# A change to a kernel

A Trainium2 kernel in raw Bass. Each change is traced through the code before it is run; then its result is given, and at the end why.

## The inputs

From the reference program:

~~~python
kernel_name = 'mk_decoder_postln_d2_seqx_r4_061b62'
~~~

The reference program's inputs, by name, type and shape:

~~~text
x: float32 [8, 256, 256]
ctx_1024: float32 [8, 256, 256]
L0_attn_norm1_w: float32 [256]
L0_attn_norm1_b: float32 [256]
L0_attn_wq: float32 [256, 256]
L0_attn_bq: float32 [256]
L0_attn_wk: float32 [256, 256]
L0_attn_bk: float32 [256]
L0_attn_wv: float32 [256, 256]
L0_attn_bv: float32 [256]
L0_attn_wg: float32 [256, 256]
L0_attn_bg: float32 [256]
L0_attn_wo: float32 [256, 256]
L0_attn_bo: float32 [256]
L0_attn_gn_w: float32 [256]
L0_attn_gn_b: float32 [256]
L0_attn_norm2_w: float32 [256]
L0_attn_norm2_b: float32 [256]
L0_attn_w_in: float32 [256, 1364]
L0_attn_b_in: float32 [1364]
L0_attn_w_out: float32 [682, 256]
L0_attn_b_out: float32 [256]
L0_xattn_w_q: float32 [256, 256]
L0_xattn_b_q: float32 [256]
L0_xattn_w_k: float32 [256, 256]
L0_xattn_b_k: float32 [256]
L0_xattn_w_v: float32 [256, 256]
L0_xattn_b_v: float32 [256]
L0_xattn_w_o: float32 [256, 256]
L0_xattn_b_o: float32 [256]
L0_ffn_W_r: float32 [256, 256]
L0_ffn_W_k: float32 [256, 256]
L0_ffn_W_v: float32 [256, 256]
L0_ffn_mu_r: float32 [256]
L0_ffn_mu_k: float32 [256]
L1_attn_W_qkv: float32 [256, 768]
L1_attn_b_qkv: float32 [768]
L1_attn_W_out: float32 [256, 256]
L1_attn_b_out: float32 [256]
L1_attn_rel_emb_k: float32 [129, 16]
L1_attn_rel_emb_v: float32 [129, 16]
L1_xattn_igate_w: float32 [4, 768]
L1_xattn_igate_b: float32 [4]
L1_xattn_fgate_w: float32 [4, 768]
L1_xattn_fgate_b: float32 [4]
L1_xattn_out_w: float32 [256]
L1_ffn_w_q: float32 [256, 2048]
L1_ffn_bn_gamma: float32 [2048]
L1_ffn_bn_beta: float32 [2048]
L1_ffn_keys: float32 [8, 64, 2, 128]
L1_ffn_down_embed: float32 [4096, 256]
L1_ffn_up_embed: float32 [4096, 256]
~~~

## The kernel

This version passes the check below. Parts that the changes do not touch are left out, as marked.

~~~python
import math
from contextlib import ExitStack
import concourse.bass as bass
from concourse import mybir
import numpy as np
P = 128
BATCHES = 8
SEQ = 256
D = 256
DC = D // P
TT = SEQ // P
HEADS = 16
HD = D // HEADS
GROUPS = 4
# ... lines 15 to 63 left out
def turn(pe, dst, src, ident):
    for t in range(TT):
        for c in range(DC):
            last = pe.transpose(dst[:, c, t * P:t * P + P], src[:, t, c * P:c * P + P], ident[:])
    return last
def project(pe, dst, wt, src):
    for c in range(DC):
        last = pe.matmul(dst, wt[:, c], src[:, c, :], start=c == 0, stop=c == DC - 1)
    return last
def by_token(pe, dst, src, wt):
    for t in range(TT):
        for c in range(DC):
            last = pe.matmul(dst[:, t, :], src[:, c, t * P:t * P + P], wt[:, c, :],
# ... lines 77 to 93 left out
def retention_layer(nc, mem, bank, ident, room, ident_in, x_in, x_out, w, nb):
# ... lines 95 to 101 left out
    XS = 4
    UNITS = GROUPS * nb
# ... lines 104 to 149 left out
    STEPS = range(-3, UNITS + 10)
    def unit(k):
        return k if 0 <= k < UNITS else None
# ... lines 153 to 573 left out
    def scores_read(engine):
        engine.wait_ge(s_mm, 4 * UNITS)
    def far_taken(engine):
        engine.wait_ge(far_ready, 4 * UNITS)
    def sums_taken(engine):
        engine.wait_ge(rU_ready, UNITS)
# ... lines 580 to 587 left out
def cross_attention_layer(nc, mem, bank, ident, room, before, x_out, w, nb):
# ... lines 589 to 594 left out
    XS = 5
    RING = 6
    UNITS = GROUPS * nb
# ... lines 598 to 604 left out
    xin, cT, xT = sb("xin", [XS, TT, D]), sb("cT", [2, DC, SEQ]), room(12288, 2, DC, SEQ)
# ... lines 606 to 629 left out
    STEPS = range(-4, UNITS + 10)
    def unit(k):
        return k if 0 <= k < UNITS else None
# ... lines 633 to 707 left out
    def scalar(act):
# ... lines 709 to 717 left out
        for s in STEPS:
# ... lines 719 to 724 left out
            if (b := x_turn_of(s)) is not None:
# ... lines 726 to 728 left out
                nc.scalar.activation(xT[:, b % 2], tiles(work), ACT.Copy).then_inc(xT_ready, 1)
# ... lines 730 to 805 left out
    def tensor(pe):
# ... lines 807 to 828 left out
        def second(U):
            b = U // GROUPS
            pe.wait_ge(nmx_placed[b % 2], GROUPS * 16 * (b // 2 + 1))
            for t in range(TT):
                for r in range(4):
# ... lines 834 to 836 left out
                    if t == 0 and r >= 2:
                        pe.wait_ge(max_taken, min(4 * (U + 5) + r - 1, 4 * UNITS))
# ... lines 839 to 886 left out
        def project_q(b, m):
# ... lines 888 to 890 left out
            for g in range(DC):
                last = project(pe, tiles(work)[:, g], wq[:, :, g * P:g * P + P], xT[:, b % 2])
# ... lines 893 to 949 left out
    def sums_taken(engine):
        engine.wait_ge(oU_ready, UNITS)
    return programs, dict(take_x=take_x, held=XS, give_x=give_x, ring_taken=ring_taken, work_taken=work_taken,
                          sums_taken=sums_taken)
def channel_mix_layer(nc, mem, bank, ident, before, x_out, w, nb):
    XS = 4
    UNITS = GROUPS * nb
# ... lines 957 to 1087 left out
    def tensor(pe):
        yield
        for s in STEPS:
            if (b := batch(s)) is not None:
# ... lines 1092 to 1094 left out
                if b == 0:
                    before["ring_taken"](pe, UNITS)
# ... lines 1097 to 1106 left out
            if (b := batch(s + 2)) is not None:
                pe.wait_ge(x_loaded[b % XS], 16 * (b // XS + 1))
                if b < 2:
                    before["ring_taken"](pe, UNITS - 1)
# ... lines 1111 to 1122 left out
def relative_attention_layer(nc, mem, bank, ident, room, yout, ident_in, x_in, x_out, w, nb):
# ... lines 1124 to 1134 left out
    UNITS = GROUPS * nb
# ... lines 1136 to 1144 left out
    XS = 6
    xin, xT = sb("xin", [XS, TT, D]), sb("xT", [2, DC, SEQ])
# ... lines 1147 to 1175 left out
    STEPS = range(-5, UNITS + 7)
    def unit(k):
        return k if 0 <= k < UNITS else None
# ... lines 1179 to 1276 left out
    def scalar(act, beside):
# ... lines 1278 to 1294 left out
        for s in STEPS:
            if (b := x_turn_of(s - 1)) is not None:
# ... lines 1297 to 1299 left out
                nc.scalar.activation(xT[:, b % 2], tiles(bank[0]), ACT.Copy).then_inc(xT_ready, 1)
# ... lines 1301 to 1439 left out
    def tensor(pe, beside):
# ... lines 1441 to 1449 left out
        def scores(U, s):
# ... lines 1451 to 1465 left out
            last_table = min(U + 1, UNITS - 1)
# ... lines 1467 to 1540 left out
        def all_read(s):
            if (n := min(s + 4, UNITS)) >= 1:
                pe.wait_ge(qr_act, 2 * n)
                pe.wait_ge(qr_dve, 2 * n)
            if (n := min(s + 2, UNITS)) >= 1:
                pe.wait_ge(summed_ready, 4 * n)
        for s in STEPS:
# ... lines 1548 to 1574 left out
            if (b := project_of(s)) is not None:
# ... lines 1576 to 1579 left out
                for k, wt, done in ((0, wq, q_mm), (1, wk, k_mm)):
                    for g in range(DC):
                        last = project(pe, tiles(bank[k])[:, g], wt[:, :, g * P:g * P + P], xT[:, b % 2])
# ... lines 1583 to 1585 left out
                by_token(pe, tiles(bank[2]), xT[:, b % 2], wv).then_inc(v_mm, 1)
# ... lines 1587 to 1604 left out
    def table_saved(engine):
        for k in range(2):
            engine.wait_ge(qr_saved[k], 16 * (UNITS // 2))
    def bias_read(engine):
        engine.wait_ge(summed_ready, 4 * UNITS)
    def probs_taken(engine, k):
        engine.wait_ge((pT_act, pT_dve)[k], 2 * UNITS)
    def dist_taken(engine):
        engine.wait_ge(wT_act, UNITS)
    def turned_read(engine):
        engine.wait_ge(values_mm, UNITS)
# ... lines 1616 to 1618 left out
def mlstm_layer(nc, front, bank, ident, room, before, later, x_out, w, nb):
    NH, DH = 4, 64
    HP = NH // 2
    R = NH * nb
    HW = DH + 1
    UNITS = HP * nb
# ... lines 1625 to 1643 left out
    xT = room(8192, nb, DC, SEQ)
# ... lines 1645 to 1675 left out
    percol_mm, percol_ready, d_mm, decay_ready = (sem("percol_mm"), sem("percol_ready"), sem("d_mm"),
                                                  sem("decay_ready"))
# ... lines 1678 to 1684 left out
    STEPS = range(-1, UNITS + 6)
    def unit(k):
        return k if 0 <= k < UNITS else None
# ... lines 1688 to 1701 left out
    def d_bank(U, k):
        return bank[HP * (U % 2) + k]
# ... lines 1704 to 1810 left out
    def scalar(act, beside):
        yield
        def keep_x(b):
            act.wait_ge(turned, b + 1)
            nc.scalar.activation(xT[:, b], tiles(turn_bank(b)), ACT.Copy).then_inc(xT_act, 1)
# ... lines 1816 to 1841 left out
        for s in STEPS:
            if (U := unit(s + 1)) is not None:
# ... lines 1844 to 1847 left out
                for k in range(HP):
                    row = NH * b + HP * pair + k
                    for t, cut in enumerate((slice(0, 256), slice(256, SPAN))):
                        last = nc.scalar.activation(decay[:, U % 2, k, cut], d_bank(U, k)[:, cut], ACT.Exp,
                                                    bias=percol[:, 0, t, row:row + 1])
                last.then_inc(decay_ready, 1)
# ... lines 1854 to 1866 left out
    def vector(dve, beside):
        dve.wait_ge(gates_loaded, 16 * len(gate_loads))
        def keep_x(b):
            dve.wait_ge(turned, b + 1)
            dve.tensor_copy(xT[:, b], tiles(turn_bank(b))).then_inc(xT_dve, 1)
# ... lines 1872 to 1908 left out
        for s in STEPS:
            if (U := unit(s)) is not None:
                dve.wait_ge(decay_ready, U + 1)
# ... lines 1912 to 1959 left out
    def tensor(pe, beside):
# ... lines 1961 to 1965 left out
                else:
                    pe.wait_ge(x_loaded[0], 16 * (nb - 3))
                x = xin[:, b]
            else:
                x = before["result"](pe, b)
            if b < 2:
                before["probs_taken"](pe, b)
            else:
                pe.wait_ge((xT_act, xT_dve)[b % 2], b // 2)
            turn(pe, tiles(turn_bank(b)), x, ident).then_inc(turned, 1)
        def add_lines(wide, b, src, first, last):
            at = GW * (b % 4)
            for k in range(DC):
                done = pe.matmul(bank[6][at:at + GW, SEQ:2 * SEQ], wide[:, k, b // 4], src[:, k],
                                 start=first and k == 0, stop=last and k == DC - 1)
            return done
        def lines_of_context(b):
            if b == 0:
                pe.wait_ge(consts, 1)
                before["dist_taken"](pe)
                pe.wait_ge(c_loaded, 16 * nb)
            add_lines(w_c, b, cT[:, b], b < 4, False)
        def lines_of_x(b):
            pe.wait_ge((xT_act, xT_dve)[b % 2], b // 2 + 1)
            done = add_lines(w_x, b, xT[:, b], False, b >= 4)
            if b == nb - 1:
                done.then_inc(lines_mm, 1)
        for k in range(FRONT):
            for b in ((0, 1), (2,), (3,), (4, 5), (), (), ())[k]:
                turn_x(b)
            for b in ((), (), (), (0, 1, 2), (3, 4, 5), (6, 7), ())[k]:
                lines_of_context(b)
            if k == 5:
                turn_x(nb - 2)
            for b in ((), (), (), (), (), (0, 1, 2, 3, 4, 5), (6,))[k]:
                lines_of_x(b)
            yield
        turn_x(nb - 1)
        lines_of_x(nb - 1)
        pe.wait_ge(gates_loaded, 16 * len(gate_loads))
        pe.wait_ge(lines_ready, 1)
        pe.matmul(bank[6][:, 0:SEQ], select[:], lines[:], start=True, stop=True).then_inc(gates_mm, 1)
        def products(U):
            b, pair = U // HP, U % HP
            if U >= 1:
                pe.wait_ge(c_ready, U)
            for t in range(TT):
                for k in range(HP):
                    at = slice(k * DH, k * DH + DH)
                    last = pe.matmul(qk_bank(k)[:, 256 * t:256 * t + 256 - P * t],
                                     cT[at, b, pair, t * P:t * P + P], xT[at, b, pair, t * P:SEQ],
                                     start=True, stop=True)
            last.then_inc(qk_mm, 1)
        def distances(U):
            b, pair = U // HP, U % HP
            if U >= 2:
                pe.wait_ge(decay_ready, U - 1)
            for k in range(HP):
                pe.matmul(d_bank(U, k)[:, 0:SPAN], minus[:, NH * b + HP * pair + k], m_parts[:],
                          start=True, stop=False)
                behind = d_bank(U, k)[:].rearrange("p (t s) -> p t s", t=TT)[:, :, 0:P]
                last = pe.matmul(behind, ident16[:], mask16[:], start=False, stop=True)
            last.then_inc(d_mm, 1)
        def outputs(U):
            b, pair = U // HP, U % HP
            pe.wait_ge(c_ready, U + 1)
            if U == 0:
                pe.wait_ge(v_loaded, 16 * TT * nb)
                pe.wait_ge(v_ones, 1)
                pe.wait_ge(percol_ready, 1)
            if b >= 1:
                pe.wait_ge(hn_part, b)
            for k in range(HP):
                h = HP * pair + k
                pe.matmul(h_bank(0)[:, h], c[:, U % 2, k, 0:P], v[:, b, 0, h], start=True, stop=True)
                pe.matmul(h_bank(1)[:, h], c[:, U % 2, k, P:256], v[:, b, 0, h], start=True, stop=False)
                last = pe.matmul(h_bank(1)[:, h], c[:, U % 2, k, 256:SPAN], v[:, b, 1, h], start=False, stop=True)
            last.then_inc(h_mm, 1)
        def columns(kind, row):
            for t in range(TT):
# ... lines 2046 to 2059 stand in the diff
            if (U := unit(s)) is not None and U >= 1:
                products(U)
            if (U := unit(s + 1)) is not None:
                if U == 9:
                    later["centre_taken"](pe)
                distances(U)
# ... lines 2066 to 2072 stand in the diff
        sp.wait_ge(stored[b % 2], 16 * (b // 2 + 1))
        sp.dma_start(to, batch_of(x_out, b)).then_inc(done, 16)
    def result(engine, b):
        engine.wait_ge(y_ready, b + 1)
        return yout[:, b % 2]
    def finished(engine):
        for k in range(2):
            engine.wait_ge(stored[k], 16 * (nb // 2))
    def decays_made(engine, units=UNITS):
        engine.wait_ge(decay_ready, units)
    def outputs_read(engine):
        engine.wait_ge(hn_part, nb)
    yield dict(sync=sync, gpsimd=gpsimd, scalar=scalar, vector=vector, tensor=tensor), dict(
        give_x=give_x, result=result, finished=finished, decays_made=decays_made, outputs_read=outputs_read)
def later_layers(nc, mem, bank, ident_in, x_in, x_mids, x_out, w_first, w_second, w_third, nb):
    ident = mem.enter_context(nc.sbuf_tensor("later_ident", [P, P], F32))
    FRONT_STEP = GROUPS * nb
    openings = dict(sync=(FRONT_STEP - 14, *range(FRONT_STEP - 11, FRONT_STEP - 11 + nb), FRONT_STEP - 2,
                          FRONT_STEP - 1), gpsimd=range(FRONT_STEP - 13, FRONT_STEP - 12 + nb),
                    scalar=(FRONT_STEP - 1,), vector=(FRONT_STEP - 1,), tensor=(FRONT_STEP - 1,))
    of_rel, of_mls, of_peer = {}, {}, {}
    with ExitStack() as middle:
        shared = middle.enter_context(nc.sbuf_tensor("later_shared", [P, 13312], F32))
        yout = middle.enter_context(nc.sbuf_tensor("rel_yout", [P, 2, TT, D], F32))
        def room(at, *shape):
            return shaped(shared[:, at:at + math.prod(shape)], shape)
        parts = mlstm_layer(nc, middle, bank, ident, room, of_rel, of_peer, x_mids[1], w_second, nb)
        next(parts)
        with ExitStack() as early:
            first, waits = relative_attention_layer(nc, early, bank, ident, room, yout, ident_in, x_in, x_mids[0],
                                                    w_first, nb)
        of_rel.update(waits)
        second, waits = next(parts)
        of_mls.update(waits)
        parts = peer_layer(nc, mem, bank, ident, of_mls, x_mids[1], x_out, w_third, nb)
        next(parts)
    third, waits = next(parts)
    of_peer.update(waits)
    def chained(name, engine):
        last = third[name](engine)
        def beside_mls(s):
            next(last)
        steps = second[name](engine, beside_mls)
        def beside(s):
            if s in openings[name] or s >= FRONT_STEP:
                next(steps)
        first[name](engine, beside)
        for _ in steps:
            pass
        for _ in last:
            pass
    with nc.Block() as block:
        @block.sync
        def _(sp):
            chained("sync", sp)
        @block.gpsimd
        def _(pool):
            chained("gpsimd", pool)
        @block.scalar
        def _(act):
            chained("scalar", act)
        @block.vector
        def _(dve):
            chained("vector", dve)
        @block.tensor
        def _(pe):
            chained("tensor", pe)
def peer_layer(nc, mem, bank, ident, before, x_in, x_out, w, nb):
    PH, NK, TOP = 8, 64, 8
    BLOCKS = 2 * PH
    COLS = 32
    TOKENS = nb * SEQ
    CH = 32
    PICKS = PH * TOP
    XW = D + 1
    XS = 3
    SLOTS = 16
    TILES = TT * nb
    LEAD = 12
    NSLOT = 2
# ... lines 2153 to 2170 left out
    xT, xcT = sb("xT", [2, DC, SEQ]), sb("xcT", [DC, SEQ])
# ... lines 2172 to 2298 left out
    def scalar(act):
        def keep_turned(m):
# ... lines 2301 to 2307 left out
            nc.scalar.activation(xT[:, m % 2], tiles(bank[2]), ACT.Copy).then_inc(xT_ready, 1)
# ... lines 2309 to 2504 left out
    def tensor(pe):
# ... lines 2506 to 2573 left out
        def go_down(d):
# ... lines 2575 to 2583 left out
            for e in range(2):
                last = project(pe, tiles(bank[3 + k % 2])[:, e], down[:, :, 2 * k + e, :], xT[:, m % 2])
# ... lines 2586 to 2680 left out
    both = np.stack([padded(w_in[:, :HID], HC * P), padded(w_in[:, HID:], HC * P)], 1)
# ... lines 2682 to 2774 left out
    ident = mem.enter_context(nc.sbuf_tensor("first_ident", [P, P], F32))
# ... lines 2776 to 2820 left out
        bank = [banks.enter_context(nc.psum_tensor(f"bank{k}", [P, 512], F32)) for k in range(8)]
# ... lines 2822 to 2851 left out
~~~

## The check

Each version is built for the chip and then run in the instruction-level simulator with its race detector on. The run must end, and the outputs must be finite and agree with the reference within bounds. A version can fail by a data race, a semaphore race, a deadlock, NaN or inf, wrong values, a read of memory that it has not written, or a refusal by the build. The simulator fills memory that was never written with NaN and refuses most reads of bytes that still belong to an earlier tile. The race detector takes semaphore waits and drains, with what follows from them, as order. Queue order serves between TensorE's matmuls and transposes, except in the row-tile case below; on another engine it does not order a compute instruction's write after an earlier compute instruction's read, whatever the distance. It also counts as data races, when nothing orders them, two engines on one PSUM bank and 32-partition quadrant, reads included; two matmuls from different row tiles of one tiling mode into one bank and quadrant; and two Pool instructions in which different Q7 cores both read or both write the same 16 partitions, the cores being counted from each operand's start partition. A wait on an engine's compute instruction covers its earlier compute instructions. Most reads of SBUF or PSUM bytes last written under another tensor's name are refused, padding included.

## Change 1, to the kernel above

~~~diff
--- before.py
+++ after.py
@@ -2046,14 +2046,17 @@
                 at = (kind * TT + t) * R
                 last = pe.transpose(bank[6][:, at:at + R], row[0:R, t * P:t * P + P], ident[0:R, 0:R])
             last.then_inc(percol_mm, 1)
-        def keep_going(n):
+        def keep_more(s):
+            pe.wait_ge(decay_ready, s + 1)
+            pe.matmul(d_bank(s, 0)[:], ident[:], xT[:, 0].rearrange("p c s -> p (c s)"), start=True, stop=True)
+        def keep_going(n, dst):
             for _ in range(n):
-                pe.matmul(d_bank(1, 0)[:], ident[:], xT[:, 0].rearrange("p c s -> p (c s)"), start=True, stop=True)
+                pe.matmul(dst[:], ident[:], xT[:, 0].rearrange("p c s -> p (c s)"), start=True, stop=True)
         products(0)
-        keep_going(4)
+        keep_going(4, d_bank(1, 0))
         pe.wait_ge(a_ready, 1)
         columns(0, a)
-        keep_going(2)
+        keep_going(2, d_bank(1, 0))
         pe.wait_ge(exact_ready, 1)
         pe.wait_ge(m_ready, 1)
         for s in STEPS:
@@ -2066,7 +2069,10 @@
             if s == 0:
                 pe.wait_ge(floor_ready, 1)
                 columns(1, floor_row)
+                keep_going(4, bank[7])
             if (U := unit(s - 1)) is not None:
+                if 2 <= s < UNITS:
+                    keep_more(s)
                 outputs(U)
             beside(s)
     def give_x(sp, b, to, done):
~~~

### Trace

1. Hunks in order.
 - `keep_more(s)` is new. It waits `decay_ready >= s + 1`, then writes all 512 columns of `d_bank(s, 0)` from `ident` and `xT[:, 0]`.
 - `keep_going` takes a destination. Its two old calls pass `d_bank(1, 0)`, that is `bank[2]`.
 - At `s == 0`, after `columns(1, floor_row)`, four matmuls go to `bank[7]`.
 - For `2 <= s < UNITS`, `keep_more(s)` runs before `outputs(s - 1)`.
 - No semaphore increment, buffer or allocation is added.

2. The old calls. `keep_going(4, d_bank(1, 0))` and `keep_going(2, d_bank(1, 0))` produce the same instructions as before, and both names resolve in the same function. Nothing moves there.

3. Operand legality. `ident[:]` is [128, 128] and `xT[:, 0]` rearranged is [128, 2*256] = [128, 512], fp32. The output is `[P, 512]` F32, exactly one 2 KiB bank. Contraction is over 128 partitions, so these are full-array matmuls with no row tiling. In the new calls `start=True, stop=True` overwrites.

4. Does `d_bank(s, 0)` still have a reader when `keep_more(s)` writes? `d_bank(U, k)` is `bank[HP * (U % 2) + k]` with HP = 2. So even units use banks 0 and 1, odd units 2 and 3, and `keep_more` touches bank 0 or bank 2. ScalarE reads `d_bank(U, k)[:, cut]` for k = 0, 1 and increments `decay_ready` once on the last of the four activations. Value s + 1 therefore means units 0..s are read.
 - s = 2: wait 3, write bank 0. Unit 2's distances were issued at step 1 and its exponentials are done. Step 2 itself issued `distances(3)` into banks 2 and 3, which are different banks.
 - s = 9: wait 10, write bank 2, while `distances(10)` is in banks 0 and 1.
 - s = 15: wait 16, write bank 2. `unit(16)` is None, so there is no new distance.
 The ScalarE read is closed by `pe.wait_ge(decay_ready, s + 1)`, because a wait on the last activation covers the earlier ones.

5. Does the junk survive into later distances? `distances(s + 2)` goes to the same bank at step s + 1, later on the same queue. The Trainium skill's PSUM page says matmuls start and complete in program order, so the two writes are ordered. Its first matmul has `start=True` and covers `0:SPAN`. The columns of `behind` are 0:128 and 256:384, which lie inside a SPAN of 384 (the `products` widths 256 + 128 agree with that span). The `start=True` clears the bank's written bits and overwrites `0:SPAN`. The mask then adds onto fresh values. Columns 384:512 keep junk, but ScalarE's cuts end at SPAN.

6. Could the tighter wait deadlock? At PE step s, `distances(s)` was issued at step s - 1, so the input for decay s is already out. Decay s is in ScalarE's step s - 1, ahead of that step's other work. Its two-deep `decay[:, U % 2]` buffer needs unit s - 2 consumed, and `products(s)` has already waited `c_ready >= s`, which covers units 0..s-1. In this layer the one thing now held behind decay s is `outputs(s - 1)`. A cycle would need ScalarE, in step s - 2 or earlier, to wait for h of unit s - 1, a unit beyond its own step. `outputs` is issued one step late, and the loops run to UNITS + 5 as a tail, which points to consumers lagging. The scalar lines 1854 to 1866 are left out. The printed lines show no cycle. At the ends, s = 2 waits 3 and s = 15 waits 16 = UNITS, both reachable totals.

7. `beside(s)` comes after `keep_more(s)` on PE, and on ScalarE decay s comes after `beside(s - 2)`. PE has issued its own `beside(s - 1)` by then, so the interleaved third layer adds no visible cycle either.

8. Is `bank[7]` free at s = 0? Known users are d in 0..3 and gates and columns in bank 6, with qk and h needing two banks each. `outputs(0)` waits `percol_ready`, although no operand of it is `percol`. That wait makes sense if h occupies bank 6, where `columns` is read out, and so h would be 6 and 7 and qk 4 and 5. The definitions are in omitted lines. Under that layout the four matmuls precede `outputs(0)` at s = 1, which starts each head with `start=True`, and DVE and ScalarE have nothing to read from bank 7 until `h_mm`.

9. Earlier readers of bank 7. Any turning through it is closed by `lines_of_x(b)`, which waits `(xT_act, xT_dve)[b % 2], b // 2 + 1` for every b up to nb - 1. The relative layer must have finished its last result before `turn_x(nb - 1)` can take it by `before["result"](pe, b)`. An unread accumulation of that layer in bank 7 is thus unlikely.

10. Is `xT[:, 0]` intact until s = 15? Formerly batch 0's last reads were `products(1)` and the fillers. Writes to it are the `keep_x` copies, one per b, each into its own `xT[:, b]`, all waited for. `room(8192, nb, ...)` with nb = 8 spans 4096 elements to 12288 inside the 13312 of `later_shared`. The PEER layer's first part allocates while `middle` is open. Its second part may reuse the space. Among the exports, `outputs_read` and `finished` would cover `products(15)`. `outputs(15)` at step 16 follows `keep_more(15)` on PE, so either wait covers the new reads too. No printed line rewrites batch 0's slot earlier.

11. Does the third layer hold data in bank 0 or 2 when `keep_more` writes? `if U == 9: later["centre_taken"](pe)` shows that it borrows an odd-unit bank (2 or 3) between decay 7 and `distances(9)`. That loan needs `decays_made` with units = 8.
 - `keep_more(7)`, bank 2, runs in step 7 before `beside(7)`. If the loan is written in `beside(7)`, it comes after the junk on the queue.
 - `distances(9)` at step 8 waits for the loan's reader; `keep_more(8)` goes to bank 0; `keep_more(9)` to bank 2 comes after that wait.
 A loan made in `beside(6)` would be hit, but that would stall PE on decay 7 a step early. The writing line is left out.

12. The tail is similar. The third layer's x transposes use `bank[2]` (`tiles(bank[2])` in `keep_turned`). `keep_more(15)` is the last filler, before `beside(15)`. Only a start in `beside(14)` would collide, and that would have to wait for decay 15 first. The printed lines do not show such a start.

13. Weighing. The riskiest new access is the write of `d_bank(s, 0)`. Its ScalarE reader is closed by `pe.wait_ge(decay_ready, s + 1)`, and its successor by PE order and `start=True`. The junk is never consumed. What remains is a possible clash with the third layer's borrowing of bank 2, which would show as a data race, but no printed line puts that loan before the filler. The forecast is a pass.

Verdict before the run: it passes the check (chance of passing: 70 in 100).

### Result

The version passed the check.

## Why change 1 passed

A near version failed with a data race:

~~~text
PsumBankConflict: PSUM bank conflict (core 0): Activation READ(bank2) and the earlier PE WRITE(bank2) both use PSUM bank 2, partitions 0-31, and nothing orders them: the earlier instruction is PE instruction #4431 and engine Activation is only synchronized with PE instructions through #4425.
Prior Instruction I-17145 :  PE Matmult out=[dt.float32@bank2_set:[[512, 128], [1, 512]]] in=[dt.float32@later_shared_set+8192:[[13312, 128], [1, 512]], dt.float32@later_ident_set:[[128, 128], [1, 128]]] start_tensor_calc=True stop_tensor_calc=True tile_size=(128, 128) tile_position=(0, 0) 
[cut]
~~~

From that version to this one:

~~~diff
--- before.py
+++ after.py
@@ -2050,12 +2050,12 @@
             pe.wait_ge(decay_ready, s + 1)
             pe.matmul(d_bank(s, 0)[:], ident[:], xT[:, 0].rearrange("p c s -> p (c s)"), start=True, stop=True)
-        def keep_going(n):
+        def keep_going(n, dst):
             for _ in range(n):
-                pe.matmul(d_bank(1, 0)[:], ident[:], xT[:, 0].rearrange("p c s -> p (c s)"), start=True, stop=True)
+                pe.matmul(dst[:], ident[:], xT[:, 0].rearrange("p c s -> p (c s)"), start=True, stop=True)
         products(0)
-        keep_going(4)
+        keep_going(4, d_bank(1, 0))
         pe.wait_ge(a_ready, 1)
         columns(0, a)
-        keep_going(2)
+        keep_going(2, d_bank(1, 0))
         pe.wait_ge(exact_ready, 1)
         pe.wait_ge(m_ready, 1)
@@ -2070,5 +2070,5 @@
                 pe.wait_ge(floor_ready, 1)
                 columns(1, floor_row)
-                keep_going(4)
+                keep_going(4, bank[7])
             if (U := unit(s - 1)) is not None:
                 if 2 <= s < UNITS:
~~~

The easiest place to break is the filler burst at `s == 0`. Earlier in the same step, before `columns(1, floor_row)`, `distances(1)` has written `bank[2]` and `bank[3]` and incremented `d_mm`, and ScalarE reads those banks for decay 1. A PE write issued after that increment is not covered by a wait on it. The passing line `keep_going(4, bank[7])` keeps the burst out of the d banks.

In the near version, `keep_going(4)` wrote `d_bank(1, 0)`, which is `bank[2]`. The message shows this pair: an Activation READ of bank2 against a PE write of 512 columns from `later_shared_set+8192`, the `xT[:, 0]` operand. If `distances(1)` ends at #4425, two transposes of `columns(1, floor_row)` and four fillers end exactly at #4431. The message names no source line, so that numbering is likely; the diff settles which write it is, since the only instructions it changes are this burst's, moved out of `bank[2]`.

The deciding rule, from the message and the PSUM page, is that two engines on one bank and quadrant need an order. The early calls may still use `d_bank(1, 0)` because `distances(1)`, issued later on PE, overwrites it before signalling. `keep_more(s)` writes after decay s by `pe.wait_ge(decay_ready, s + 1)`, and before `distances(s + 2)`.

On a chip. No chip run of this version is shown, and a pass in the simulator leaves that open.

The trace in hindsight. The forecast was right. Steps 4 and 5 decided `keep_more`: the `decay_ready` wait closes the earlier reader, and PE order with `start=True` closes the next one. The trace did not ask why the `s == 0` burst avoids `d_bank(1, 0)`, where the near version failed; step 8 only tested whether `bank[7]` is free, from a guessed layout of the qk and h banks. Steps 6, 7, 9, 11 and 12 lean on left-out lines about ScalarE order, earlier users of bank 7 and the third layer's loan of a bank. The pass settles those doubts for the simulator only.

To carry over. When filler matmuls are added to a PSUM bank, check whether they are issued after the increment that releases that bank to another engine; a wait on that increment does not cover them.
